# A change to a kernel

A Trainium2 kernel in raw Bass. Each change is traced through the code before it is run; then its result is given, and at the end why.

## The inputs

From the reference program:

~~~python
kernel_name = 'mk_flamingo_gated_d2_seqx_r8_9b69f9'
~~~

The reference program's inputs, by name, type and shape:

~~~text
x: float32 [32, 64, 128]
ctx_1024: float32 [32, 64, 128]
g_xattn: float32 [2]
g_ffn: float32 [2]
L0_xattn_Wq: float32 [128, 128]
L0_xattn_bq: float32 [128]
L0_xattn_Wk: float32 [128, 128]
L0_xattn_bk: float32 [128]
L0_xattn_Wv: float32 [128, 128]
L0_xattn_bv: float32 [128]
L0_xattn_Wo: float32 [128, 128]
L0_xattn_bo: float32 [128]
L0_ffn_Wr: float32 [128, 8]
L0_ffn_W1: float32 [8, 128, 512]
L0_ffn_b1: float32 [8, 512]
L0_ffn_W2: float32 [8, 512, 128]
L0_ffn_b2: float32 [8, 128]
L1_xattn_Wq: float32 [128, 128]
L1_xattn_bq: float32 [128]
L1_xattn_Wk: float32 [128, 128]
L1_xattn_bk: float32 [128]
L1_xattn_Wv: float32 [128, 128]
L1_xattn_bv: float32 [128]
L1_xattn_Wo: float32 [128, 128]
L1_xattn_bo: float32 [128]
L1_ffn_w_gate: float32 [352, 128]
L1_ffn_w_up: float32 [352, 128]
L1_ffn_w_down: float32 [128, 352]
~~~

## The kernel

This version passes the check below. Parts that the changes do not touch are left out, as marked.

~~~python
from contextlib import ExitStack
import numpy as np
import concourse.bass as bass
from concourse import mybir
F32 = mybir.dt.float32
I32 = mybir.dt.int32
ALU = mybir.AluOpType
ACT = mybir.ActivationFunctionType
AX = mybir.AxisListType.X
P = 128
B, S, D = 32, 64, 128
TILES = B * S // P
H, HD = 16, 8
E, FF, TOPK = 8, 512, 2
# ... lines 15 to 17 left out
BLK = 16
FINE = 2.0 ** 22
EPS = 1e-5
G4 = TILES // 4
PAIRS = TILES // 2
RPT = 2
MOE_TILES = (B * TOPK + E * (RPT - 1)) // RPT
SLOTS = RPT * MOE_TILES
NCOL = max(B, MOE_TILES)
# ... lines 27 to 30 left out
ROWS = B + SPARE
RADIX = 64
RPC = 4
CODES = SLOTS // RPC
CODE_MAX = RADIX ** RPC - 1
TOP4 = 4
_COLS = [
    ("ident", P), ("wk0", D), ("wk0r", D), ("wq0", D), ("wq0r", D), ("cos", S), ("sin", S), ("wv0", D),
    ("bias0", 4), ("gate", 4), ("half", TILES),
    ("wo0", 2 * D), ("bv_col", 32), ("wo_t", D), ("wr", E), ("iota_e", E), ("iota_s", SLOTS), ("spare", SLOTS), ("iota_j", MOE_TILES), ("before_b", B), ("ones", P),
    ("bcol", 1), ("before_e", E), ("upto_e", E), ("b2", D),
    ("dft", P), ("wq1", D), ("wk1", D), ("wv1", D), ("bias1", 3), ("heads", 15 * H), ("idft_p", P), ("idft_r", P),
# ... lines 43 to 51 left out
class Steps:
# ... lines 53 to 56 left out
    def did(self, ins):
        ins.then_inc(self.sem, 1)
        self.n += 1
        return ins
    def mark(self, ins):
        self.did(ins)
# ... lines 63 to 65 left out
    def settle(self):
        self.eng.wait_ge(self.sem, self.base + self.n)
    def step(self, ins):
        self.did(ins)
        self.settle()
def build(nc, a):
    with ExitStack() as ctx:
        def sb(name, cols, dt=F32):
            return ctx.enter_context(nc.sbuf_tensor("s_" + name, [P] + list(cols), dt))
        x = sb("x", [TILES, D])
        xn = sb("xn", [TILES, D])
        xt = sb("xt", [ROWS * S])
        ctxS = sb("ctxT", [ROWS * S])
        ctxN = sb("ctxN", [TILES, D])
        par = sb("par", [NPAR])
        wall = sb("wall", [E, WEXP])
        region = sb("region", [28480])
        small = sb("small", [2000])
        ps = ctx.enter_context(nc.psum_tensor("ps", [P, 8, 512], F32))
# ... lines 85 to 96 left out
        def pc(name, parts=P):
            lo, hi = COL[name]
            return par[0:parts, lo:hi]
# ... lines 100 to 116 left out
        ctxF = carve(8192, TILES * P)
# ... lines 118 to 120 left out
        wB = carve(17424, SLOTS)
        NW = 2 * MT * P + MLP
        NB_W = NW // BLK
        wnat, wv, wm, wd_ = (carve(19712 + NW * i, NW) for i in range(4))
        wguT, wdT = carve(24320, 2 * MT * P), carve(25088, MT, D)
        xf, qf = carve(10240, TILES * P), carve(12288, B, 2, DFT)
# ... lines 127 to 132 left out
        gx = carve(26880, TILES // 2, H, HD)
        of1, of2 = carve(10240, TILES, P), carve(12288, TILES, P)
# ... lines 135 to 139 left out
        stats, mv, ve, rstd = sm(TILES, 6), sm(TILES, 2), sm(TILES), sm(TILES)
        negmean, shift, spare = sm(TILES), sm(TILES), sm(1)
        tg, b64 = sm(4), sm(3)
        mx = [sm(H) for _ in range(2)]
        pooled, lg, lmax, lidx, lidf = sm(B), sm(E), sm(8), sm(8).bitcast(mybir.dt.uint32), sm(2)
        ld, le, lw = sm(1), sm(1), sm(2)
        ls = sm(1)
        oh, mem, wt, wtT = sm(2, E), sm(E), sm(E), sm(B)
        tcol, tend, base2, rank = sm(NCOL), sm(MOE_TILES), sm(E), sm(E)
        slot_t, slot_k, ohs, ohb, ohw = sm(2, E), sm(2), sm(2, SLOTS), sm(SLOTS), sm(SLOTS)
        pk, pk1, packed, experts = sm(SLOTS), sm(CODES), sm(CODES).bitcast(I32), sm(MOE_TILES).bitcast(I32)
# ... lines 151 to 153 left out
        wmx, wsc, win = sm(NB_W), sm(NB_W), sm(NB_W)
        xmx, xsc, xin = ([sm(4 * D // BLK) for _ in range(2)] for _ in range(3))
        NH = MLP // BLK
        hmx, hsc, hin = ([sm(2 * NH) for _ in range(3)] for _ in range(3))
        assert taken[0] <= 2000, taken[0]
# ... lines 159 to 165 stand in the diff
        x2_tr x2_done xn_c xf_done xf_used q_done q_used pp_done hs_done hs_read hs_turned cf_ready corr_done corr_read
        dve_c lead_ready lead_exp lags_ready lags_turned gx_ready g_done of_done of_ready
        y1_done y1_ready o_done x3_done
        xn_d xv_done xm_done xd_done xq_done xqt_done xqt_used gu_done sg_done hh_done hv_done hm_done hd_done hq_done ht_done ht_used dn_done x4_done out_done dve_d""".split()
        m = {n: ctx.enter_context(nc.semaphore(n)) for n in names}
# ... lines 171 to 173 left out
        scale = float(HD) ** -0.5
        ln = {"pool": 0}
        def ln_stats(dve, st, g0, g1):
            for t in range(g0, g1):
                st.did(dve.bn_stats(stats[:, t, :], x[:, t, :]))
            st.settle()
            for t in range(g0, g1):
                st.did(dve.bn_aggr(mv[:, t, :], stats[:, t, :]))
            st.settle()
            dve.tensor_scalar(negmean[:, g0:g1], mv[:, g0:g1, 0], -1.0, None, ALU.mult).then_inc(m["ve_ready"], 1)
            dve.tensor_scalar(ve[:, g0:g1], mv[:, g0:g1, 1], EPS, None, ALU.add).then_inc(m["ve_ready"], 1)
        def normalise(eng, g0, g1, done, nth):
            eng.wait_ge(m["rstd_ready"], nth)
            for t in range(g0, g1):
                if eng is nc.scalar:
                    ins = eng.activation(xn[:, t, :], x[:, t, :], ACT.Identity, bias=shift[:, t:t + 1], scale=rstd[:, t:t + 1])
                else:
                    ins = eng.tensor_scalar(xn[:, t, :], x[:, t, :], rstd[:, t:t + 1], shift[:, t:t + 1], ALU.mult, ALU.add)
                ins.then_inc(done, 1)
        def powers(pool, g0, g1):
            ln["pool"] += 1
            pool.wait_ge(m["ve_ready"], 2 * ln["pool"])
            pool.tensor_tensor(rstd[:, g0:g1], ve[:, g0:g1], pc("half")[:, g0:g1], ALU.pow).then_inc(m["pow_done"], 1)
            pool.wait_ge(m["pow_done"], ln["pool"])
            pool.tensor_tensor(shift[:, g0:g1], negmean[:, g0:g1], rstd[:, g0:g1], ALU.mult).then_inc(m["rstd_ready"], 1)
        def blocks(z):
            return z.rearrange("p (n k) -> p n k", k=BLK)
        def spread(z, nblk):
            return z.unsqueeze(2).broadcast_to([P, nblk, BLK])
        def fp4_scale(eng, st, src, nblk, amax, sc, inv, v):
            st.step(eng.tensor_reduce(amax, blocks(src), AX, ALU.max, apply_absolute_value=True))
            st.step(eng.tensor_scalar(sc, amax, FINE / 6.0, FINE * 1e-12, ALU.mult, ALU.max))
            st.step(eng.reciprocal(inv, sc))
            return fp4_shrunk(eng, blocks(v), blocks(src), spread(inv, nblk))
        def fp4_shrunk(eng, out, src, inv):
            return eng.scalar_tensor_tensor(out, src, 1.0 - 2.0 ** -24, inv, ALU.mult, ALU.mult)
        def fp4_off(eng, out, mag, z):
            return eng.scalar_tensor_tensor(out, mag, 1.5, z, ALU.max, ALU.subtract)
        def fp4_round(eng, st, v, mag, diff):
            st.step(fp4_off(eng, diff, mag, v))
            return fp4_off(eng, diff, mag, diff)
        def fp4_unscale(eng, diff, sc, nblk, out):
            return eng.tensor_tensor(blocks(out), blocks(diff), spread(sc, nblk), ALU.mult)
        @block.sync
        def _(sp):
            xs = a["x"].rearrange("(t u) s d -> (u s) t d", u=2)
            sp.dma_start(par[:, 0:NPAR_A], a["par"][:, 0:NPAR_A]).then_inc(m["ld_par"], 16)
            for h in range(2):
                cols, ts = slice(B * S // 2 * h, B * S // 2 * (h + 1)), slice(TILES // 2 * h, TILES // 2 * (h + 1))
# ... lines 223 to 226 left out
            for e in range(E):
                sp.dma_start(wall[:, e, :], a["wall"][e]).then_inc(m["ld_wall"], 16)
            sp.wait_ge(m["x1_done"], TILES)
            sp.dma_start(wnat, a["ffn"]).then_inc(m["ld_ffn"], 16)
            sp.wait_ge(m["ld_wall"], 16 * E)
            sp.wait_ge(m["experts_ready"], 1)
            def feed(j):
                e = sp.value_load(experts[0:1, j:j + 1], min_val=0, max_val=E - 1)
# ... lines 235 to 237 left out
            for j in range(MOE_TILES):
# ... lines 239 to 245 left out
        def _(pool):
# ... lines 247 to 250 left out
            pool.memset(xt[:, B * S:ROWS * S], 0.0).then_inc(m["spare_zero"], 1)
            def bias_rows():
                pool.wait_ge(m["ld_rest"], 16)
                pool.tensor_copy(bvrep, pc("bv_col")[:, H:H + 1].broadcast_to([P, P])).then_inc(m["bias_rows"], 1)
                pool.tensor_copy(borow, pc("ident")[:, H:H + 1].broadcast_to([P, P])).then_inc(m["bias_rows"], 1)
            def head_blocks(g):
# ... lines 257 to 259 left out
                for j in range(8):
                    pool.tensor_scalar(kbd[g % 2][:, j, :], cols, hmask[:, j:j + 1], None, ALU.mult).then_inc(m["kbd_done"], 1)
            pool.wait_ge(m["hmask_ready"], 2)
            for r in range(2 * G4):
                if r == 2:
                    powers(pool, 0, 8)
                    powers(pool, 8, 16)
                pool.wait_ge(m["rope_half"], 2 * (r + 1))
                dst = (kT if r < G4 else qT)[:, 8 * (r % G4):8 * (r % G4) + 8, :]
                pool.tensor_tensor(dst, rt[r % 2][0], rt[r % 2][1], ALU.add).then_inc(m["rope_sum"], 1)
                if r == 3:
                    bias_rows()
            def bias_added(g):
                pool.wait_ge(m["xn_a_late" if g >= 2 else "xn_a"], 4 * (g % 2) + 4)
                pool.wait_ge(m["bias_ready"], 1)
                pool.tensor_tensor(x[:, 4 * g:4 * g + 4, :], x[:, 4 * g:4 * g + 4, :],
                                   bout.unsqueeze(1).broadcast_to([P, 4, D]), ALU.add).then_inc(m["x_biased"], 1)
            bias_added(0)
            bias_added(1)
            head_blocks(2)
            bias_added(2)
            bias_added(3)
# ... lines 282 to 294 stand in the diff
                    code = pool.value_load(packed[0:1, i:i + 1], min_val=0, max_val=CODE_MAX)
                    rows = [((code // RADIX ** k) % RADIX).with_bounds(min_val=0, max_val=ROWS - 1) for k in range(RPC)]
                    for j in (2 * i, 2 * i + 1):
                        if j >= 4:
                            pool.wait_ge(m["h_done"], j - 3)
                        for k in range(RPT):
# ... lines 301 to 314 stand in the diff
                if q == 6:
                    powers(pool, 0, 4)
                pool.wait_ge(m["of_done"], 2 * q + 2)
                pool.tensor_tensor(of1[:, 2 * q:2 * q + 2, :], of1[:, 2 * q:2 * q + 2, :], of2[:, 2 * q:2 * q + 2, :],
                                   ALU.add).then_inc(m["of_ready"], 1)
# ... lines 320 to 322 left out
            powers(pool, 4, 8)
            powers(pool, 8, 12)
            x_unscale(0)
            powers(pool, 12, 16)
            x_unscale(1)
            for q in range(PAIRS + 1):
# ... lines 329 to 335 left out
                if g < G4 and q % 2 == 1:
                    x_unscale(g)
        @block.scalar
        def _(act):
            def preload(function):
                act.activation(spare, pc("gate")[:, 0:1], function).then_inc(m["preloaded"], 1)
# ... lines 342 to 345 left out
            act.activation(tg, pc("gate"), ACT.Tanh).then_inc(m["gates"], 1)
# ... lines 347 to 353 left out
            def x_transposed(g):
                act.wait_ge(m["tr1"], g + 1)
                act.copy(xt[:, 512 * g:512 * g + 512], ps[:, 6 + g % 2, :]).then_inc(m["tr1_used"], 1)
# ... lines 357 to 360 left out
            normalise(act, 0, TILES // 2, m["xn_a"], 1)
            x_transposed(0)
            x_transposed(1)
            def second_blocks(first):
# ... lines 365 to 367 left out
                for j in range(first, first + 4):
# ... lines 369 to 387 left out
                act.copy(anT[t % 2], ps[:, 6 + t % 2, 2 * P:3 * P]).then_inc(m["at_copied"], 1)
            exponent(0)
            for t in range(TILES):
                probs_turned(t)
                if t + 1 < TILES:
# ... lines 393 to 400 stand in the diff
                act.copy(ctxF[:, 512 * g:512 * g + 512], ps[:, 4 + g % 2, :]).then_inc(m["cf_used"], 1)
            def tokens_turned(g):
                act.wait_ge(m["tr2"], g + 1)
                act.copy(xt[:, 512 * g:512 * g + 512], ps[:, 6 + g % 2, :]).then_inc(m["tr2_used"], 1)
            for h in range(2):
                for g in (2 * h, 2 * h + 1):
                    context_turned(g)
                for g in (2 * h, 2 * h + 1):
                    tokens_turned(g)
            act.wait_ge(m["ld_ready"], 1)
            act.activation(le[0:B], ld[0:B], ACT.Exp).then_inc(m["le_ready"], 1)
            for g in range(2 * G4):
                act.wait_ge(m["kv_done"], g + 1)
                rows = slice(8 * (g % G4), 8 * (g % G4) + 8)
                plain, swapped = (kf, kfs) if g < G4 else (vf, vfs)
                src = ps[:, 6 + g % 2, :].rearrange("p (b c s) -> p b c s", c=2, s=DFT)
                act.copy(plain[:, rows], src)
# ... lines 418 to 426 stand in the diff
                    ins = act.activation(hg[j % 3][:, c, :], ps[:, j % 3, RPT * S * c:RPT * S * (c + 1)], ACT.Gelu,
                                         bias=wbuf[j % 6][:, FF + FC * D + c:FF + FC * D + c + 1])
                ins.then_inc(m["hg_done"], 1)
# ... lines 430 to 435 stand in the diff
                act.copy(dst, ps[:, 6 + g % 2, 0:MT * P]).then_inc(m["wq_used"], 1)
            def x_turned(g):
                act.wait_ge(m["xf_done"], g + 1)
                act.copy(xf[:, 512 * g:512 * g + 512], ps[:, 2 * (g % 2), :]).then_inc(m["xf_used"], 1)
# ... lines 440 to 450 left out
            def turn_gx(k):
                act.wait_ge(m["lags_turned"], k + 1)
                if k:
                    act.wait_ge(m["g_done"], 4 * k)
                act.copy(gx, ps[:, 6, 0:P].rearrange("p (t h) -> p t h", h=H).unsqueeze(3).broadcast_to([P, TILES // 2, H, HD])
                         ).then_inc(m["gx_ready"], 1)
# ... lines 457 to 469 stand in the diff
            q_turned(2)
            q_turned(3)
            preload(ACT.Exp)
            heads_turned(0)
# ... lines 474 to 488 left out
            def magnitude(q):
# ... lines 490 to 492 left out
                act.activation(hm[q % 2], hh[q % 2].rearrange("p a n -> p (a n)"), ACT.Abs, scale=FINE).then_inc(m["hm_done"], 1)
            def x_magnitude(g):
                act.wait_ge(m["xv_done"], g + 1)
                if g >= 2:
# ... lines 497 to 512 stand in the diff
                if q + 1 < PAIRS:
                    silu(q + 1)
                if q < PAIRS:
                    magnitude(q)
                if g < G4 and q % 2 == 0:
# ... lines 518 to 524 left out
        def _(dve):
            st = Steps(dve, m["dve_a"])
# ... lines 527 to 529 left out
            dve.tensor_reduce(hsum, pc("ident").rearrange("p (h d) -> p h d", d=HD), AX, ALU.add).then_inc(m["hmask_ready"], 1)
            dve.wait_ge(m["hmask_ready"], 1)
            dve.tensor_tensor(hmask, hsum[:, 0:8], hsum[:, 8:H], ALU.add).then_inc(m["hmask_ready"], 1)
            for r in range(2 * G4):
                if r == 2:
                    for h in range(2):
                        dve.wait_ge(x_sem[h], 16)
                        ln_stats(dve, st, 8 * h, 8 * h + 8)
                col = COL["bias0"][0] + (2 if r < G4 else 0)
# ... lines 539 to 541 left out
                for j, table in enumerate(("cos", "sin")):
                    dve.scalar_tensor_tensor(
                        rt[r % 2][j], ps[:, 2 * (r % 2) + j, :].rearrange("p (b s) -> p b s", s=S), par[:, col + j:col + j + 1],
                        pc(table).unsqueeze(1).broadcast_to([P, 8, S]), ALU.add, ALU.mult).then_inc(m["rope_half"], 1)
                if r in (2, 5):
                    dve.wait_ge(m["rope_sum"], 1)
                    dve.wait_ge(m["hmask_ready"], 2)
                    for j in range(0 if r == 2 else 4, 4 if r == 2 else 8):
                        dve.tensor_scalar(kbd[0][:, j, :], kT[:, 0:8, :].rearrange("p b s -> p (b s)"), hmask[:, j:j + 1], None,
                                          ALU.mult).then_inc(m["kbd_first"], 1)
                if r == 3:
                    normalise(dve, TILES // 2, TILES, m["xn_a_late"], 2)
# ... lines 554 to 557 left out
            def row_max(t):
                dve.wait_ge(m["s_done"], t + 1)
                dve.tensor_reduce(mx[t % 2], scores(t % 2), AX, ALU.max).then_inc(m["mx_done"], 1)
            def subtract(t):
# ... lines 562 to 564 left out
                else:
                    dve.wait_ge(m["rope_sum"], 2 * G4 - 1 + t)
                dve.tensor_tensor(ssub[t % 2], scores(t % 2), mx[t % 2].unsqueeze(2).broadcast_to([P, H, S]),
                                  ALU.subtract).then_inc(m["s_sub"], 1)
            def inverse_sums(t):
                dve.wait_ge(m["pv_done"], t + 1)
                dve.reciprocal(rl[t % 2], values_out(t % 2)[:, :, HD]).then_inc(m["rl_done"], 1)
            def divide(t):
                dve.wait_ge(m["rl_done"], t + 1)
                dve.tensor_tensor(an[t % 2].rearrange("p (h d) -> p h d", d=HD), values_out(t % 2)[:, :, 0:HD],
                                  rl[t % 2].unsqueeze(2).broadcast_to([P, H, HD]), ALU.mult).then_inc(m["an_done"], 1)
            def add_out(t):
                dve.wait_ge(m["y_done"], t + 1)
                dve.wait_ge(m["x_biased"], t // 4 + 1)
                dve.scalar_tensor_tensor(x[:, t, :], ps[:, 6 + t % 2, 3 * P:4 * P], tg[:, 0:1], x[:, t, :],
                                         ALU.mult, ALU.add).then_inc(m["x1_done"], 1)
# ... lines 581 to 584 left out
            dve.tensor_scalar(bout, ps[:, 4, 0:D], tg[:, 0:1], None, ALU.mult).then_inc(m["bias_ready"], 1)
            row_max(1)
            subtract(1)
            for t in range(TILES):
                if t + 2 < TILES:
                    row_max(t + 2)
                inverse_sums(t)
                if t + 2 < TILES:
                    subtract(t + 2)
# ... lines 594 to 621 stand in the diff
            sr.step(dve.tensor_tensor(ld[0:B], lmax[0:B, 1:2], lmax[0:B, 0:1], ALU.subtract))
            dve.sem_inc(m["ld_ready"], 1)
            for k in range(2):
                sr.did(dve.tensor_scalar(oh[0:B, k, :], pc("iota_e", B), lidf[0:B, k:k + 1], None, ALU.is_equal))
            sr.settle()
            dve.wait_ge(m["le_ready"], 1)
            sr.did(dve.tensor_tensor(mem[0:B], oh[0:B, 0, :], oh[0:B, 1, :], ALU.add))
            sr.step(dve.tensor_scalar(ls[0:B], le[0:B], 1.0, None, ALU.add))
            sr.step(dve.reciprocal(lw[0:B, 0:1], ls[0:B]))
            sr.step(dve.tensor_tensor(lw[0:B, 1:2], le[0:B], lw[0:B, 0:1], ALU.mult))
            sr.step(dve.tensor_scalar(wt[0:B], oh[0:B, 0, :], lw[0:B, 0:1], None, ALU.mult))
            dve.scalar_tensor_tensor(wt[0:B], oh[0:B, 1, :], lw[0:B, 1:2], wt[0:B], ALU.mult, ALU.add).then_inc(m["route_in"], 1)
            dve.wait_ge(m["route_mm"], 2)
            sr.did(dve.tensor_copy(rank[0:B], ps[0:B, 2, 0:E]))
            sr.did(dve.tensor_copy(wtT[0:E], ps[0:E, 3, 0:B]))
# ... lines 637 to 667 stand in the diff
                dve.wait_ge(m["kv_used"], G4 * (n + 1))
                for c, z in enumerate(pair):
                    dve.tensor_scalar(z[:, :, c, 0], z[:, :, c, 0], b64[:, 1 + n:2 + n], None, ALU.add).then_inc(m["kv_biased"], 1)
            def rows_of(i):
                code = dve.value_load(packed[0:1, i:i + 1], min_val=0, max_val=CODE_MAX)
                return [((code // RADIX ** k) % RADIX).with_bounds(min_val=0, max_val=ROWS - 1) for k in range(RPC)]
            def collect(j, rows):
# ... lines 675 to 677 left out
                for k, b in enumerate(rows):
                    row = acc[:, bass.ds(b, 1), :].rearrange("p a s -> p (a s)")
                    w = wB[:, RPT * j + k:RPT * j + k + 1]
                    dve.scalar_tensor_tensor(row, ps[:, 4 + j % 2, S * k:S * k + S], w, row, ALU.mult, ALU.add).then_inc(m["acc_done"], 1)
            rows = rows_of(0)
            for i in range(CODES):
                collect(2 * i, rows[0:RPT])
# ... lines 685 to 690 stand in the diff
                return z[:, 4 * g:4 * g + 4, :].rearrange("p t d -> p (t d)")
            def moe_out(g):
                dve.wait_ge(m["x2_tr"], g + 1)
                dve.scalar_tensor_tensor(group(x, g), ps[:, 4 + g % 2, :], tg[:, 1:2], group(x, g),
                                         ALU.mult, ALU.add).then_inc(m["x2_done"], 1)
                dve.wait_ge(m["x2_done"], g + 1)
                ln_stats(dve, dc, 4 * g, 4 * g + 4)
            def products(g):
                rows = slice(8 * g, 8 * g + 8)
                dve.wait_ge(m["q_used"], g + 1)
                dc.step(dve.tensor_scalar(qf[:, rows, 0, 0], qf[:, rows, 0, 0], b64[:, 0:1], None, ALU.add))
                dve.wait_ge(m["kv_biased"], 2)
                for z, k in ((pp, kf), (pq, kfs)):
                    dve.tensor_tensor(z[:, rows].rearrange("p b c s -> p (b c s)"), qf[:, rows].rearrange("p b c s -> p (b c s)"),
                                      k[:, rows].rearrange("p b c s -> p (b c s)"), ALU.mult).then_inc(m["pp_done"], 1)
            def best_lags(k):
# ... lines 707 to 709 left out
                for b in range(2):
                    dc.did(dve.max(v8[:, b, :], corr[:, b, :]))
                dc.settle()
                for b in range(2):
                    dc.did(dve.max_index(i8[:, b, :], v8[:, b, :], corr[:, b, :]))
                dve.tensor_tensor(d4, v8[:, :, 0:TOP4], v8[:, :, 0:1].broadcast_to([P, 2, TOP4]), ALU.subtract).then_inc(m["lead_ready"], 1)
                dc.settle()
                dc.step(dve.tensor_copy(i4f, i8[:, :, 0:TOP4]))
                dc.did(dve.tensor_tensor(eq, pc("iota_t").unsqueeze(1).unsqueeze(1).broadcast_to([P, 2, TOP4, S]),
                                         i4f.unsqueeze(3).broadcast_to([P, 2, TOP4, S]), ALU.is_equal))
                dve.wait_ge(m["lead_exp"], k + 1)
                dc.step(dve.tensor_reduce(s4, e4, AX, ALU.add))
                dc.step(dve.reciprocal(s4, s4))
                dc.step(dve.tensor_tensor(w4, e4, s4.unsqueeze(2).broadcast_to([P, 2, TOP4]), ALU.mult))
                dc.step(dve.tensor_tensor(eq, eq, w4.unsqueeze(3).broadcast_to([P, 2, TOP4, S]), ALU.mult))
                if k:
                    dve.wait_ge(m["lags_turned"], k)
                dve.tensor_reduce(gw, eq.rearrange("p b k s -> p b s k"), AX, ALU.add).then_inc(m["lags_ready"], 1)
            def roll_values(q):
# ... lines 729 to 731 left out
                for z, (o, v) in enumerate(((of1, vf), (of2, vfs))):
                    dve.tensor_tensor(o[:, 2 * q:2 * q + 2, :], gps[:, :, z, :],
                                      v[:, 4 * q:4 * q + 4].rearrange("p (t u) c s -> p t (u c s)", t=2), ALU.mult).then_inc(m["of_done"], 1)
            def bias_added(g):
                dve.wait_ge(m["bo_scaled"], 1)
                dve.wait_ge(m["xn_c"], 4 * g + 4)
                dve.tensor_tensor(x[:, 4 * g:4 * g + 4, :], x[:, 4 * g:4 * g + 4, :],
                                  bo1g.unsqueeze(1).broadcast_to([P, 4, D]), ALU.add).then_inc(m["bo_added"], 1)
            for g in range(G4):
                moe_out(g)
            dve.tensor_scalar(bo1g, pc("bo1"), tg[:, 2:3], None, ALU.mult).then_inc(m["bo_scaled"], 1)
            for g in range(G4):
# ... lines 744 to 751 left out
            def attention_out(g):
                dve.wait_ge(m["bo_added"], g + 1)
                dve.wait_ge(m["o_done"], g + 1)
                dve.scalar_tensor_tensor(group(x, g), ps[:, 3, :], tg[:, 2:3], group(x, g), ALU.mult, ALU.add).then_inc(m["x3_done"], 1)
            def x_stats(g):
                dve.wait_ge(m["x3_done"], g + 1)
                ln_stats(dve, dd, 4 * g, 4 * g + 4)
            def x_scale(g):
                u = g % 2
                dve.wait_ge(m["xn_d"], 4 * g + 4)
                if g >= 2:
                    dve.wait_ge(m["xqt_done"], g - 1)
                fp4_scale(dve, dd, xn[:, 4 * g:4 * g + 4, :].rearrange("p t d -> p (t d)"), 4 * D // BLK,
# ... lines 765 to 768 left out
            def pair_step(q):
                u, w, n3 = q % 2, (q - 1) % 2, q % 3
                first, second = q < PAIRS, 1 <= q <= PAIRS
                if first:
                    dve.wait_ge(m["sg_done"], q + 1)
                    dve.tensor_tensor(hh[u], sg[u], ps[:, 3:5, 0:MLP], ALU.mult).then_inc(m["hh_done"], 1)
                if second:
                    dve.wait_ge(m["hm_done"], q)
                    dd.step(fp4_off(dve, hd[w], hm[w], hh[w].rearrange("p a n -> p (a n)")))
                    fp4_off(dve, hd[w], hm[w], hd[w]).then_inc(m["hd_done"], 1)
                if first:
# ... lines 780 to 783 left out
                    k = dd.mark(dve.tensor_reduce(hmx[n3], blocks(flat), AX, ALU.max, apply_absolute_value=True))
                if q >= 3:
                    finish(q - 3)
                if first:
                    dd.after(k)
                    dd.step(dve.tensor_scalar(hsc[n3], hmx[n3], FINE / 6.0, FINE * 1e-12, ALU.mult, ALU.max))
                    dd.step(dve.reciprocal(hin[n3], hsc[n3]))
                    fp4_shrunk(dve, blocks(flat), blocks(flat), spread(hin[n3], 2 * NH)).then_inc(m["hv_done"], 1)
            def finish(q):
                dve.wait_ge(m["dn_done"], q + 1)
                both = x[:, 2 * q:2 * q + 2, :].rearrange("p t d -> p (t d)")
                dve.scalar_tensor_tensor(both, ps[:, 7, 0:2 * D], tg[:, 3:4], both, ALU.mult, ALU.add).then_inc(m["x4_done"], 1)
# ... lines 796 to 810 left out
            for q in range(PAIRS + 3):
                g = q // 2 + 2
                pair_step(q)
                if g < G4:
                    (x_scale if q % 2 == 0 else x_round)(g)
        @block.tensor
        def _(pe):
            mm, tr = pe.matmul, pe.transpose
            ident = pc("ident")
            pe.wait_ge(m["ld_par"], 16)
            pe.wait_ge(m["ld_ctx0"], 16)
            def project(r):
                src = ctxT if r < G4 else shaped(xt[:, 0:B * S], (B, S))
                cols = src[:, 8 * (r % G4):8 * (r % G4) + 8, :].rearrange("p b s -> p (b s)")
                if r >= 2:
                    pe.wait_ge(m["rope_half"], 2 * (r - 1))
                w = ("wk0", "wk0r") if r < G4 else ("wq0", "wq0r")
                mm(ps[:, 2 * (r % 2), :], pc(w[0]), cols, start=True, stop=True)
                mm(ps[:, 2 * (r % 2) + 1, :], pc(w[1]), cols, start=True, stop=True).then_inc(m["proj"], 1)
            def values(r):
                if r >= 2:
                    pe.wait_ge(m["v_used"], 2 * (r - 1))
                for k in range(4):
                    for half in range(2):
                        ins = mm(ps[S * half:S * half + S, 4 + r % 2, D * k:D * k + D], ctxT[:, 4 * r + k, :], pc("wv0"),
# ... lines 836 to 851 left out
            for h in range(2):
                for g in (2 * h, 2 * h + 1):
# ... lines 854 to 856 left out
                    turn(g, xn, 6 + g % 2, m["tr1"])
                for g in (2 * h, 2 * h + 1):
                    pe.wait_ge(m["tr1_used"], g + 1)
                    project(G4 + g)
# ... lines 861 to 863 left out
            def keys_queries(t):
# ... lines 865 to 871 left out
                pe.wait_ge(m["rope_sum"], G4 + g + 1)
                if t >= 2:
                    pe.wait_ge(m["s_sub"], t - 1)
                else:
                    pe.wait_ge(m["rope_half"], 4 * G4 - 2 + 2 * t)
                for n in range(4):
# ... lines 878 to 880 left out
                    ins = mm(ps[S * row:S * row + S, 2 * (t % 2) + half, :], qT[rows, 2 * t + row, :],
# ... lines 882 to 894 left out
            def weigh_values(t):
                pe.wait_ge(m["pt_done"], 2 * t + 2)
                if t >= 2:
                    pe.wait_ge(m["x1_done"], t - 1)
                else:
                    pe.wait_ge(m["tr1_used"], G4)
                n = 2 * (HD + 1)
                for c in range(8):
                    for row in range(2):
                        ins = mm(ps[S * row:S * row + S, 6 + t % 2, n * c:n * c + n], pT[t % 2][:, c, S * row:S * row + S],
# ... lines 905 to 909 left out
            def project_out(t):
                pe.wait_ge(m["at_copied"], t + 1)
                mm(ps[:, 6 + t % 2, 3 * P:4 * P], anT[t % 2], pc("wo_t"), start=True, stop=True).then_inc(m["y_done"], 1)
            keys_queries(0)
            pe.wait_ge(m["ld_rest"], 16)
            pe.wait_ge(m["v_used"], 4 * G4)
            pe.wait_ge(m["bias_rows"], 2)
            mm(ps[:, 4, 0:D], bvrep, pc("wo_t"), start=True, stop=False)
            mm(ps[:, 4, 0:D], borow, pc("wo0")[:, 0:D], start=False, stop=True).then_inc(m["bias_product"], 1)
            keys_queries(1)
            for t in range(TILES):
                turn_probs(t)
                if t + 2 < TILES:
# ... lines 923 to 928 left out
            turn_output(TILES - 1)
            project_out(TILES - 1)
            pe.wait_ge(m["ld_ctxn"], 16)
            def context_to_frequency(g):
                if g >= 2:
                    pe.wait_ge(m["cf_used"], g - 1)
                for k in range(4):
                    ins = mm(ps[:, 4 + g % 2, P * k:P * k + P], ctxN[:, 4 * g + k, :], pc("dft"), start=True, stop=True)
                ins.then_inc(m["cf_done"], 1)
            def turn_tokens(g):
                pe.wait_ge(m["xn_b_late" if g >= 2 else "xn_b"], 4 * (g % 2) + 4)
                if g >= 2:
                    pe.wait_ge(m["tr2_used"], g - 1)
                turn(g, xn, 6 + g % 2, m["tr2"])
            def context_kv(n):
                pe.wait_ge(m["cf_used"], G4)
                if n >= 2:
# ... lines 946 to 964 stand in the diff
            tr(ps[0:E, 3, 0:B], wt[0:B], pc("ident", B)[:, 0:B]).then_inc(m["route_mm"], 1)
# ... lines 966 to 979 stand in the diff
                w = wbuf[j % 6]
                pe.wait_ge(w_sem[j % 6], 16 * (j // 6 + 1))
                pe.wait_ge(m["xg_done"], RPT * (j + 1))
                if j >= 3:
                    pe.wait_ge(m["hg_done"], j - 2)
                for c in range(FC):
                    ins = mm(ps[:, j % 3, RPT * S * c:RPT * S * (c + 1)], w[:, P * c:P * c + P], xg[j % 4], start=True, stop=True)
                ins.then_inc(m["h_done"], 1)
            def second(j):
# ... lines 989 to 992 left out
                for c in range(FC):
                    ins = mm(ps[:, 4 + j % 2, 0:RPT * S], w[:, FF + D * c:FF + D * c + D], hg[j % 3][:, c, :],
# ... lines 995 to 998 left out
            for j in range(MOE_TILES):
                if j + 2 < MOE_TILES:
# ... lines 1001 to 1003 left out
            for g in range(3):
                if g == 2:
                    pe.wait_ge(m["wq_used"], 1)
                for k in range(MT):
                    if g < 2:
                        ins = tr(ps[:, 6 + g % 2, P * k:P * k + P], wv[:, P * (MT * g + k):P * (MT * g + k) + P], ident)
                    else:
                        n = min(P, MLP - P * k)
                        lo = 2 * MT * P + P * k
                        ins = tr(ps[0:n, 6, P * k:P * k + P], wv[:, lo:lo + n], ident)
                ins.then_inc(m["wq_tr"], 1)
            pe.wait_ge(m["acc_done"], SLOTS)
            for g in range(G4):
# ... lines 1017 to 1021 left out
            def to_frequency(g):
                pe.wait_ge(m["xn_c"], 4 * g + 4)
                if g >= 2:
                    pe.wait_ge(m["xf_used"], g - 1)
                for k in range(4):
                    ins = mm(ps[:, 2 * (g % 2), P * k:P * k + P], xn[:, 4 * g + k, :], pc("dft"), start=True, stop=True)
                ins.then_inc(m["xf_done"], 1)
            def queries(g):
# ... lines 1030 to 1032 left out
                mm(ps[:, 2 * (g % 2) + 1, :], pc("wq1"), xf[:, 512 * g:512 * g + 512], start=True, stop=True).then_inc(m["q_done"], 1)
            def sum_heads(g):
                pe.wait_ge(m["pp_done"], 2 * g + 2)
                if g == 0:
                    pe.wait_ge(m["x2_done"], G4)
                if g == 2:
                    pe.wait_ge(m["hs_read"], 1)
                for k in range(4):
                    t = (4 * g + k) % 8
                    lo = COL["heads"][0] + H * (7 - t)
                    for n, z in enumerate((pp, pq)):
                        b = 2 * (4 * g + k)
                        ins = mm(ps[:, 4 + n, 0:P], par[:, lo:lo + P], z[:, b:b + 2].rearrange("p b c s -> p (b c s)"),
# ... lines 1046 to 1048 left out
            def correlate(h):
# ... lines 1050 to 1057 left out
                for n, w in enumerate(("idft_p", "idft_r")):
                    ins = mm(ps[:, 7, 0:P], cfT[:, n, :], pc(w), start=(n == 0), stop=(n == 1))
# ... lines 1060 to 1079 left out
            def spectrum(q):
# ... lines 1081 to 1083 left out
                for k in range(2):
                    ins = mm(ps[:, q % 2, 2 * P * k:2 * P * k + 2 * P], gx[:, (2 * q + k) % 8].rearrange("p h d -> p (h d)"),
                             pc("dft_g"), start=True, stop=True)
                ins.then_inc(m["g_done"], 1)
            def out_product(g):
                pe.wait_ge(m["of_ready"], 2 * g + 2)
                for k in range(4):
                    ins = mm(ps[:, 2, P * k:P * k + P], of1[:, 4 * g + k, :], pc("wo1"), start=True, stop=True)
                ins.then_inc(m["y1_done"], 1)
            def out_tokens(g):
# ... lines 1094 to 1096 left out
                mm(ps[:, 3, :], pc("idft_o"), y1.rearrange("p a b -> p (a b)"), start=True, stop=True).then_inc(m["o_done"], 1)
# ... lines 1098 to 1111 left out
            for g in range(2, G4):
# ... lines 1113 to 1121 left out
            def gate_up(t):
# ... lines 1123 to 1125 left out
                else:
                    pe.wait_ge(m["x3_done"], G4)
                for n in range(2):
                    ins = mm(ps[:, 1 + 2 * n + t % 2, 0:MLP], xqT[(t // 4) % 2][:, P * (t % 4):P * (t % 4) + P], wguT[:, MT * P * n:MT * P * n + MLP],
# ... lines 1130 to 1140 left out
            def down(q):
# ... lines 1142 to 1144 left out
                for t in range(2):
                    for k in range(MT):
                        n = min(P, MLP - P * k)
                        ins = mm(ps[:, 7, D * t:D * t + D], hT[q % 2][0:n, t, k, :], wdT[0:n, k, :], start=(k == 0), stop=(k == MT - 1))
# ... lines 1149 to 1163 left out
def _constants():
# ... lines 1165 to 1177 left out
    c["iota_e"] = np.tile(np.arange(E), (P, 1))
    c["iota_s"] = np.tile(np.arange(SLOTS), (P, 1))
    c["spare"] = np.tile(np.arange(SLOTS) % RPT, (P, 1))
    c["iota_j"] = np.tile(np.arange(MOE_TILES), (P, 1))
# ... lines 1182 to 1201 left out
    g1 = np.concatenate([cos, cos])
    g1[DFT] = alt
# ... lines 1204 to 1263 left out
~~~

## The check

Each version is built for the chip and then run in the instruction-level simulator with its race detector on. The run must end, and the outputs must be finite and agree with the reference within bounds. A version can fail by a data race, a semaphore race, a deadlock, NaN or inf, wrong values, a read of memory that it has not written, or a refusal by the build. The simulator fills memory that was never written with NaN and refuses most reads of bytes that still belong to an earlier tile. The race detector takes semaphore waits and drains, with what follows from them, as order. Queue order serves between TensorE's matmuls and transposes, except in the row-tile case below; on another engine it does not order a compute instruction's write after an earlier compute instruction's read, whatever the distance. It also counts as data races, when nothing orders them, two engines on one PSUM bank and 32-partition quadrant, reads included; two matmuls from different row tiles of one tiling mode into one bank and quadrant; and two Pool instructions in which different Q7 cores both read or both write the same 16 partitions, the cores being counted from each operand's start partition. A wait on an engine's compute instruction covers its earlier compute instructions. Most reads of SBUF or PSUM bytes last written under another tensor's name are refused, padding included.

## Change 1, to the kernel above

~~~diff
--- before.py
+++ after.py
@@ -159,7 +159,7 @@
         names = """ld_par ld_x0 ld_x1 ld_ctx0 ld_ctx1 ld_rest ld_ctxn ld_wall ld_ffn kbd_first kbd_second kbd_done spare_zero vbd_zero vbd_half hmask_ready bias_rows bias_product bias_ready x_biased gates preloaded
         ve_ready pow_done rstd_ready xn_a xn_a_late dve_a proj rope_half rope_sum v_done v_used tr1 tr1_used
         s_done mx_done s_sub exp_done tp_done pt_done pv_done rl_done an_done at_done at_copied y_done x1_done
-        xn_b xn_b_late tr2 tr2_used pooled_ready route_mm route_in dve_r ld_ready le_ready experts_ready packed_ready acc_ready
+        xn_b xn_b_late tr2 tr2_used pool_sums pooled_ready route_mm route_in dve_r ld_ready le_ready experts_ready packed_ready acc_ready
         cf_done cf_used kv_done kv_used kv_biased
         w0 w1 w2 w3 w4 w5 xg_done h_done hg_done y2_done acc_done
         wsc_ready wabs_ready wv_ready wm_ready wq_ready wq_tr wq_used bo_scaled bo_added
@@ -282,13 +282,8 @@
             head_blocks(3)
             powers(pool, 0, 8)
             powers(pool, 8, 12)
-            powers(pool, 12, 16)
-            pool.wait_ge(m["wsc_ready"], 1)
-            pool.tensor_tensor(blocks(wv), blocks(wnat), spread(win, NB_W), ALU.mult).then_inc(m["wv_ready"], 1)
-            pool.wait_ge(m["wabs_ready"], 1)
-            pool.tensor_tensor(blocks(wm), blocks(wm), spread(win, NB_W), ALU.mult).then_inc(m["wm_ready"], 1)
-            pool.wait_ge(m["wm_ready"], 1)
-            pool.tensor_scalar(wm, wm, FINE, 1.5, ALU.mult, ALU.max).then_inc(m["wm_ready"], 1)
+            powers(pool, 12, 15)
+            powers(pool, 15, 16)
             pool.wait_ge(m["packed_ready"], 1)
             def gather(first, last):
                 for i in range(first, last):
@@ -301,14 +296,25 @@
                             b = rows[RPT * (j % 2) + k]
                             pool.tensor_copy(xg[j % 4][:, S * k:S * k + S], xt[:, bass.ds(b * S, S)]).then_inc(m["xg_done"], 1)
             gather(0, 6)
+            pool.wait_ge(m["wsc_ready"], 1)
+            pool.tensor_tensor(blocks(wv), blocks(wnat), spread(win, NB_W), ALU.mult).then_inc(m["wv_ready"], 1)
+            gather(6, 7)
+            pool.wait_ge(m["wabs_ready"], 1)
+            pool.tensor_tensor(blocks(wm), blocks(wm), spread(win, NB_W), ALU.mult).then_inc(m["wm_ready"], 1)
+            gather(7, 8)
+            pool.wait_ge(m["wm_ready"], 1)
+            pool.tensor_scalar(wm, wm, FINE, 1.5, ALU.mult, ALU.max).then_inc(m["wm_ready"], 1)
+            gather(8, 10)
             pool.wait_ge(m["wv_ready"], 1)
             pool.wait_ge(m["wm_ready"], 2)
             pool.tensor_tensor(wd_, wm, wv, ALU.subtract).then_inc(m["wm_ready"], 1)
+            gather(10, 11)
             pool.wait_ge(m["wm_ready"], 3)
             pool.tensor_tensor(wd_, wm, wd_, ALU.subtract).then_inc(m["wm_ready"], 1)
-            gather(6, CODES)
+            gather(11, 12)
             pool.wait_ge(m["wm_ready"], 4)
             fp4_unscale(pool, wd_, wsc, NB_W, wv).then_inc(m["wq_ready"], 1)
+            gather(12, CODES)
             for g in range(G4):
                 powers(pool, 4 * g, 4 * g + 4)
             for q in range(PAIRS):
@@ -393,8 +399,9 @@
                     exponent(t + 1)
                 if t >= 1:
                     output_turned(t - 1)
+                if 11 <= t < 15:
+                    normalise(act, 2 * (t - 11), 2 * (t - 11) + 2, m["xn_b"], 3)
             output_turned(TILES - 1)
-            normalise(act, 0, 8, m["xn_b"], 3)
             act.wait_ge(m["x1_done"], TILES)
             def context_turned(g):
                 act.wait_ge(m["cf_done"], g + 1)
@@ -418,9 +425,6 @@
                 for c in range(2):
                     ins = act.copy(swapped[:, rows, 1 - c], src[:, :, c])
                 ins.then_inc(m["kv_used"], 1)
-                if g == 1:
-                    act.wait_ge(m["ld_ffn"], 16)
-                    act.activation(wm, wnat, ACT.Abs).then_inc(m["wabs_ready"], 1)
             def gelu(j):
                 act.wait_ge(m["h_done"], j + 1)
                 for c in range(FC):
@@ -430,6 +434,9 @@
             preload(ACT.Gelu)
             for j in range(MOE_TILES):
                 gelu(j)
+                if j == 6:
+                    act.wait_ge(m["ld_ffn"], 16)
+                    act.activation(wm, wnat, ACT.Abs).then_inc(m["wabs_ready"], 1)
             for g in range(3):
                 act.wait_ge(m["wq_tr"], g + 1)
                 dst = wdT.rearrange("p c d -> p (c d)") if g == 2 else wguT[:, MT * P * g:MT * P * (g + 1)]
@@ -457,13 +464,13 @@
             def y1_turned(g):
                 act.wait_ge(m["y1_done"], g + 1)
                 act.copy(y1.rearrange("p a b -> p (a b)"), ps[:, 2, :]).then_inc(m["y1_ready"], 1)
-            normalise(act, 0, 4, m["xn_c"], 6)
-            normalise(act, 4, 8, m["xn_c"], 7)
+            normalise(act, 0, 4, m["xn_c"], 7)
+            normalise(act, 4, 8, m["xn_c"], 8)
             x_turned(0)
-            normalise(act, 8, 12, m["xn_c"], 8)
+            normalise(act, 8, 12, m["xn_c"], 9)
             x_turned(1)
             q_turned(0)
-            normalise(act, 12, 16, m["xn_c"], 9)
+            normalise(act, 12, 16, m["xn_c"], 10)
             x_turned(2)
             q_turned(1)
             x_turned(3)
@@ -497,16 +504,16 @@
                     act.wait_ge(m["xd_done"], g - 1)
                 act.activation(qm[g % 2], qv[g % 2], ACT.Abs, scale=FINE).then_inc(m["xm_done"], 1)
             y1_turned(2)
-            normalise(act, 0, 4, m["xn_d"], 10)
+            normalise(act, 0, 4, m["xn_d"], 11)
             y1_turned(3)
-            normalise(act, 4, 8, m["xn_d"], 11)
+            normalise(act, 4, 8, m["xn_d"], 12)
             x_magnitude(0)
             preload(ACT.Silu)
-            normalise(act, 8, 12, m["xn_d"], 12)
+            normalise(act, 8, 12, m["xn_d"], 13)
             turned_x(0)
             x_magnitude(1)
             silu(0)
-            normalise(act, 12, 16, m["xn_d"], 13)
+            normalise(act, 12, 16, m["xn_d"], 14)
             turned_x(1)
             for q in range(PAIRS + 1):
                 g = q // 2 + 2
@@ -594,28 +601,22 @@
                 divide(t)
                 if t >= 1:
                     add_out(t - 1)
-                if t in (9, 13):
-                    g0, g1 = (0, 8) if t == 9 else (8, 12)
+                if t in (9, 13, 15):
+                    g0, g1 = {9: (0, 8), 13: (8, 12), 15: (12, 15)}[t]
                     dve.wait_ge(m["x1_done"], g1)
                     ln_stats(dve, st, g0, g1)
+            normalise(dve, 8, 12, m["xn_b_late"], 4)
             add_out(TILES - 1)
             dve.wait_ge(m["x1_done"], TILES)
-            ln_stats(dve, st, 12, TILES)
+            ln_stats(dve, st, TILES - 1, TILES)
             sr = Steps(dve, m["dve_r"])
             sr.step(dve.tensor_scalar(b64, pc("bias1"), float(S), None, ALU.mult))
-            normalise(dve, 8, 12, m["xn_b_late"], 4)
-            normalise(dve, 12, TILES, m["xn_b_late"], 5)
-            for g in range(G4):
-                dve.wait_ge(m["tr2_used"], g + 1)
-                dve.tensor_reduce(pooled[:, 8 * g:8 * g + 8], xt[:, 512 * g:512 * g + 512].rearrange("p (b s) -> p b s", s=S),
-                                  AX, ALU.add).then_inc(m["pooled_ready"], 1)
-            dve.wait_ge(m["ld_ffn"], 16)
-            sr.step(dve.tensor_reduce(wmx, blocks(wnat), AX, ALU.max, apply_absolute_value=True))
-            sr.step(dve.tensor_scalar(wsc, wmx, FINE / 6.0, FINE * 1e-12, ALU.mult, ALU.max))
-            sr.step(dve.reciprocal(win, wsc))
-            dve.tensor_scalar(win, win, 1.0 - 2.0 ** -24, None, ALU.mult).then_inc(m["wsc_ready"], 1)
+            normalise(dve, 12, TILES - 1, m["xn_b_late"], 5)
+            normalise(dve, TILES - 1, TILES, m["xn_b_late"], 6)
+            dve.wait_ge(m["pool_sums"], 1)
+            dve.tensor_copy(pooled, ps[:, 0, 0:B]).then_inc(m["pooled_ready"], 1)
             dve.wait_ge(m["route_mm"], 1)
-            sr.step(dve.tensor_scalar(lg[0:B], ps[0:B, 0, 0:E], 1.0 / S, None, ALU.mult))
+            sr.step(dve.tensor_scalar(lg[0:B], ps[0:B, 1, 0:E], 1.0 / S, None, ALU.mult))
             sr.step(dve.max(lmax[0:B], lg[0:B]))
             sr.step(dve.max_index(lidx[0:B], lmax[0:B], lg[0:B]))
             sr.did(dve.tensor_copy(lidf[0:B], lidx[0:B, 0:2]))
@@ -637,31 +638,33 @@
             sr.step(dve.tensor_scalar(tcol[0:E], ps[0:E, 1, 0:NCOL], 1.0 / RPT, (RPT - 1) / (2.0 * RPT), ALU.mult, ALU.add))
             dve.tensor_scalar(tcol[0:E], tcol[0:E], 1.5 * 2 ** 23, 1.5 * 2 ** 23, ALU.add, ALU.subtract).then_inc(m["route_in"], 1)
             dve.wait_ge(m["route_mm"], 3)
-            sr.did(dve.tensor_tensor(tend[0:E], ps[0:E, 5, 0:MOE_TILES], pc("iota_j", E), ALU.is_le))
+            dve.tensor_tensor(tend[0:E], ps[0:E, 5, 0:MOE_TILES], pc("iota_j", E), ALU.is_le).then_inc(m["route_in"], 1)
             sr.step(dve.scalar_tensor_tensor(base2[0:B], ps[0:B, 4, 0:E], float(RPT), rank[0:B], ALU.mult, ALU.add))
             for k in range(2):
                 sr.did(dve.tensor_tensor(slot_t[0:B, k, :], oh[0:B, k, :], base2[0:B], ALU.mult))
             sr.settle()
             sr.step(dve.tensor_reduce(slot_k[0:B], slot_t[0:B], AX, ALU.add))
+            dve.wait_ge(m["route_mm"], 4)
+            dve.tensor_scalar(experts[0:1], ps[0:1, 3, 0:MOE_TILES], float(E - 1), None, ALU.min).then_inc(m["experts_ready"], 1)
             for k in range(2):
                 sr.did(dve.tensor_scalar(ohs[0:B, k, :], pc("iota_s", B), slot_k[0:B, k:k + 1], None, ALU.is_equal))
             sr.settle()
             sr.did(dve.tensor_tensor(ohb[0:B], ohs[0:B, 0, :], ohs[0:B, 1, :], ALU.add))
             sr.step(dve.tensor_scalar(ohw[0:B], ohs[0:B, 0, :], lw[0:B, 0:1], None, ALU.mult))
             dve.scalar_tensor_tensor(ohw[0:B], ohs[0:B, 1, :], lw[0:B, 1:2], ohw[0:B], ALU.mult, ALU.add).then_inc(m["route_in"], 1)
-            dve.wait_ge(m["route_mm"], 4)
-            sr.did(dve.tensor_copy(wB, ps[:, 1, 0:SLOTS]))
+            dve.wait_ge(m["route_mm"], 5)
             sr.step(dve.scalar_tensor_tensor(pk[0:1], ps[0:1, 0, 0:SLOTS], 0.0, pc("spare", 1), ALU.is_equal, ALU.mult))
             sr.step(dve.scalar_tensor_tensor(pk[0:1], ps[0:1, 0, 0:SLOTS], float(NONE), pk[0:1], ALU.add, ALU.add))
-            dve.tensor_scalar(experts[0:1], ps[0:1, 0, SLOTS:SLOTS + MOE_TILES], float(E - 1), None, ALU.min).then_inc(m["experts_ready"], 1)
             slot = pk[0:1].rearrange("p (j k) -> p j k", k=RPC)
             high = slot[:, :, RPC - 1]
             for k in reversed(range(RPC - 1)):
                 sr.step(dve.scalar_tensor_tensor(pk1[0:1], high, float(RADIX), slot[:, :, k], ALU.mult, ALU.add))
                 high = pk1[0:1]
             dve.tensor_copy(packed[0:1], pk1[0:1]).then_inc(m["packed_ready"], 1)
+            sr.did(dve.tensor_copy(wB, ps[:, 1, 0:SLOTS]))
             dve.tensor_copy(acc[:, 0:B, :], ps[:, 2, 0:B].unsqueeze(2).broadcast_to([P, B, S])).then_inc(m["acc_ready"], 1)
             dve.memset(acc[:, B:ROWS, :], 0.0).then_inc(m["acc_ready"], 1)
+            sr.settle()
             dve.wait_ge(m["packed_ready"], 1)
             dve.wait_ge(m["acc_ready"], 2)
             for n, pair in enumerate(((kf, kfs), (vf, vfs))):
@@ -685,6 +688,16 @@
                 ahead = rows_of(i + 1) if i + 1 < CODES else None
                 collect(2 * i + 1, rows[RPT:RPC])
                 rows = ahead
+                if i == 1:
+                    dve.wait_ge(m["ld_ffn"], 16)
+                    sr.did(dve.tensor_reduce(wmx, blocks(wnat), AX, ALU.max, apply_absolute_value=True))
+                if i == 2:
+                    sr.settle()
+                    sr.step(dve.tensor_scalar(wsc, wmx, FINE / 6.0, FINE * 1e-12, ALU.mult, ALU.max))
+                    sr.did(dve.reciprocal(win, wsc))
+                if i == 3:
+                    sr.settle()
+                    dve.tensor_scalar(win, win, 1.0 - 2.0 ** -24, None, ALU.mult).then_inc(m["wsc_ready"], 1)
             dve.wait_ge(m["acc_done"], SLOTS)
             dc = Steps(dve, m["dve_c"])
             def group(z, g):
@@ -946,19 +959,27 @@
                     pe.wait_ge(m["kv_used"], n - 1)
                 mm(ps[:, 6 + n % 2, :], pc("wk1" if n < G4 else "wv1"), ctxF[:, 512 * (n % G4):512 * (n % G4) + 512],
                    start=True, stop=True).then_inc(m["kv_done"], 1)
+            def pool_tokens(first, last):
+                for t in range(first, last):
+                    pe.wait_ge(*((m["xn_b_late"], t - 7) if t >= 8 else (m["xn_b"], t + 1)))
+                    ins = mm(ps[:, 0, 2 * t:2 * t + 2], xn[:, t, :], pc("dft")[:, 0:P:S], start=True, stop=True)
+                return ins
             context_to_frequency(0)
+            pool_tokens(0, 8)
+            turn_tokens(0)
             context_to_frequency(1)
-            pe.wait_ge(m["x1_done"], TILES)
-            turn_tokens(0)
             turn_tokens(1)
+            pool_tokens(8, 15)
+            turn_tokens(2)
             context_to_frequency(2)
+            pool_tokens(15, TILES).then_inc(m["pool_sums"], 1)
             context_to_frequency(3)
-            turn_tokens(2)
             turn_tokens(3)
-            pe.wait_ge(m["pooled_ready"], G4)
-            mm(ps[0:B, 0, 0:E], pooled, pc("wr"), start=True, stop=True).then_inc(m["route_mm"], 1)
+            pe.wait_ge(m["pooled_ready"], 1)
+            mm(ps[0:B, 1, 0:E], pooled, pc("wr"), start=True, stop=True).then_inc(m["route_mm"], 1)
             context_kv(0)
             context_kv(1)
+            context_kv(2)
             pe.wait_ge(m["route_in"], 1)
             mm(ps[0:E, 1, 0:NCOL], mem[0:B], pc("ones", B)[:, 0:NCOL], start=True, stop=True)
             mm(ps[0:B, 2, 0:E], pc("before_b", B), mem[0:B], start=True, stop=True)
@@ -966,14 +987,15 @@
             pe.wait_ge(m["route_in"], 2)
             mm(ps[0:B, 4, 0:E], tcol[0:E, 0:B], pc("before_e", E), start=True, stop=True)
             mm(ps[0:E, 5, 0:MOE_TILES], pc("upto_e", E), tcol[0:E, 0:MOE_TILES], start=True, stop=True).then_inc(m["route_mm"], 1)
-            context_kv(2)
             context_kv(3)
             pe.wait_ge(m["route_in"], 3)
+            mm(ps[0:1, 3, 0:MOE_TILES], pc("ones", E)[:, 0:1], tend[0:E], start=True, stop=True).then_inc(m["route_mm"], 1)
+            context_kv(4)
+            pe.wait_ge(m["route_in"], 4)
             mm(ps[0:1, 0, 0:SLOTS], pc("bcol", B), ohb[0:B], start=True, stop=True)
-            mm(ps[0:1, 0, SLOTS:SLOTS + MOE_TILES], pc("ones", E)[:, 0:1], tend[0:E], start=True, stop=True)
             mm(ps[:, 1, 0:SLOTS], pc("ones", B), ohw[0:B], start=True, stop=True)
             mm(ps[:, 2, 0:B], pc("b2", E), wtT[0:E], start=True, stop=True).then_inc(m["route_mm"], 1)
-            for n in range(4, 2 * G4):
+            for n in range(5, 2 * G4):
                 context_kv(n)
             pe.wait_ge(m["acc_ready"], 1)
             def hidden(j):
~~~

### Trace

1. The hunks, in the diff's order.
- Names: adds semaphore `pool_sums`.
- Pool: `powers(12, 16)` splits into (12, 15) and (15, 16); the fp4 weight work on `wv`, `wm`, `wd_` moves between gathers.
- Scalar: `normalise` of tiles 0 to 7 into `xn` moves into trips 11 to 14; the `wabs_ready` activation moves to after `gelu(6)`; later `nth` values rise by one.
- Vector: statistics at t = 15 for tiles 12 to 14, `normalise(8, 12)` before the last `add_out`, `pooled` copied from PSUM bank 0, logits from bank 1, `experts` from bank 3, `wB` copied later, weight scales inside the MoE loop.
- Tensor: adds `pool_tokens` into bank 0, reorders the turns, removes `pe.wait_ge(m["x1_done"], TILES)`, adds a fifth `route_mm`, moves `context_kv`.

2. Are the `rstd_ready` counts right? Calls of `powers` in order: (0,8), (8,16), (0,8), (8,12), (12,15), (15,16) are 1 to 6; four MoE groups are 7 to 10; the final four are 11 to 14. The waits read 3, 4, 5, 6, then 7 to 10, then 11 to 14. Each Vector `ln_stats` adds 2 to `ve_ready` in the same order: t = 9, 13, 15, then tile 15. The counts agree.

3. Can Scalar's trip 11 stall for ever on `rstd_ready` 3? Vector emits those statistics at t = 9 after `x1_done` 8, and Pool serves them after `head_blocks(3)`. That helper's waits are left out. In the printed lines nothing Pool waits for comes from Scalar's trip 11 or later.

4. Does `normalise` of tiles 0 to 7 read `x` too early? The third `rstd_ready` follows `dve.wait_ge(m["x1_done"], 8)` and the statistics, so tiles 0 to 7 hold their final values of the first cross-attention.

5. Is bank 0 free for `pool_tokens(0, 8)`? Scores use banks `2 * (t % 2) + half`, so tile 14 is the last in banks 0 and 1. Its readers `row_max(14)` and `subtract(14)` stand before `divide(15)` on Vector. The `at_copied` 16 chain that `project_out(15)` waits for leads back through the normalised tile `an`, written by `divide(15)`. A wait on that covers the earlier reads, so bank 0 is clear.

6. What guarded banks 6 and 7? `project_out(t)` writes `ps[:, 6 + t % 2, 3 * P:4 * P]`, and `add_out(t)` reads those columns on Vector, then increments `x1_done`. Tile 14 lies in bank 6 and tile 15 in bank 7, over all 128 partitions. Formerly `pe.wait_ge(m["x1_done"], TILES)` stood before `turn_tokens(0)`, which writes bank 6, and `turn_tokens(1)`, which writes bank 7. That line is gone.

7. Does another wait stand in its place? The Tensor queue now runs `project_out(15)`, the `ld_ctxn` wait, `context_to_frequency(0)` (bank 4, no wait for g < 2), `pool_tokens(0, 8)`, `turn_tokens(0)`, `context_to_frequency(1)`, `turn_tokens(1)`. `pool_tokens(0, 8)` waits for `xn_b` 1 to 8, and the two turns wait for `xn_b` 4 and 8. Scalar makes those increments in trips 11 to 14, and step 4 shows that they depend on `x1_done` 8 only. `weigh_values(15)` waits for `x1_done` 14, which covers `add_out(13)` and no later one.

8. Could the attention chain cover `add_out(14)`? In Vector's trip 15 the order is `divide(15)`, then `add_out(14)`. The chain into `project_out(15)` comes from `divide(15)`, hence covers `add_out(13)` from trip 14 but not `add_out(14)`. `add_out(15)` comes after the loop, statistics for tiles 12 to 14 and four `normalise` instructions. It waits for `y_done` 16, which is the very matmul that Tensor leaves behind before going on.

9. Does a later wait arrive in time? `pool_tokens(8, 15)` waits for `xn_b_late` 1, which follows `add_out(14)` on Vector, but it is issued after `turn_tokens(1)`. `pool_tokens(15, TILES)` waits for `xn_b_late` 8, which follows `add_out(15)`, later still. Scalar's own `x1_done` wait precedes only its `cf_used` copies, first needed by `context_to_frequency(2)`. The body of `turn` is left out; its printed arguments are the tile group, source, bank and completion semaphore, and both calls place their waits outside it.

10. Does the conflict count? By the Trainium skill's PSUM page, a TensorE write and a VectorE read on one bank and quadrant collide even at disjoint columns. Here `turn_tokens(1)` writes bank 7 while `add_out(15)` may still read columns 384 to 511 of it, and a group of four transposes covers the same 512 columns. With `add_out(15)` delayed behind statistics and `normalise`, the overlap is likely in time as well as unordered. `turn_tokens(0)` and `add_out(14)` on bank 6 are unordered too.

11. The routing banks. Bank 3 is rewritten by the `tend` product after `route_in` 3; Vector's `wtT` copy from bank 3 precedes the instruction that gives this increment. Bank 0 is rewritten after `route_in` 4, after `pooled`. `wB` reads bank 1 before the `acc` copy whose `acc_ready` 1 releases `hidden`. These hold.

12. The MoE reordering. `MOE_TILES` is 36 and `CODES` 18. `gather(0, 6)` supplies tiles 0 to 11. Vector gives `wsc_ready` after tile 7, and Scalar gives `wabs_ready` after `gelu(6)`, so Pool's waits are served without a cycle. Pool's first `wm` write waits for `wabs_ready`.

13. Weighing: counts, routing and the MoE order hold. The two turns into banks 6 and 7 have lost their order after `add_out(14)` and `add_out(15)`, on every schedule of the printed waits. The forecast is a data race on PSUM, met before any wrong value could reach an output; the remaining doubt is a wait inside the unseen body of `turn`.

Verdict before the run: it fails with a data race (chance of passing: 5 in 100).

### Result

The version failed with a data race.

~~~text
PsumBankConflict: PSUM bank conflict (core 0): PE WRITE(ps) and the earlier DVE READ(ps) both use PSUM bank 6, partitions 0-31, and nothing orders them: the earlier instruction is DVE instruction #180 and engine PE is only synchronized with DVE instructions through #179.
Prior Instruction I-2708 : DVE TensorScalarPtr wait:S[x_biased]>=4 out=[dt.float32@s_x_set+1792:[[2048, 128], [1, 128]]] in=[dt.float32@ps_set+3456:[[4096, 128], [1, 128]], dt.float32@s_small_set+193:[[2000, 128], [1, 1]], dt.float32@s_x_set+1792:[[2048, 128], [1, 128]]] op0=AluOpType.mult reverse0=False op1=AluOpType.add reverse1=False apply_transpose=False is_tensor_scalar_addr=False is_scalar_tensor_tensor=True is_tensor_tensor_scan=False negate_second_output=False  update:S[x1_done]++1
Current Instruction I-4992 :  PE Matmult wait:S[xn_b]>=4 out=[dt.float32@ps_set+3072:[[4096, 128], [1, 128]]] in=[dt.float32@s_par_set:[[3552, 128], [1, 128]], dt.float32@s_xn_set:[[2048, 128], [1, 128]]] start_tensor_calc=True stop_tensor_calc=True is_transpose=True tile_size=(128, 128) tile_position=(0, 0) 
~~~

## Trying a fix

Steps 6 to 9 found this. The matmul waiting for `xn_b` 4 opens `turn_tokens(0)` at column 0 of bank 6; the DVE read, tile 14 at column 384, is `add_out(14)`, which gives `x1_done` 15. A repair must supply counts 15 and 16 before the turns of banks 6 and 7.

~~~diff
--- before.py
+++ after.py
@@ -953,4 +953,6 @@
                 if g >= 2:
                     pe.wait_ge(m["tr2_used"], g - 1)
+                else:
+                    pe.wait_ge(m["x1_done"], TILES - 1 + g)
                 turn(g, xn, 6 + g % 2, m["tr2"])
             def context_kv(n):
~~~

`x1_done` 15 covers `add_out(14)` before bank 6 is rewritten, and 16 covers `add_out(15)` before bank 7. Later turns follow through `tr2_used`. No cycle arises: before `add_out(15)`, Vector needs only Pool's `rstd_ready` 4 and `y_done` 16, and Tensor issued that product earlier. Both early token sums stay ahead of the full wait. The remaining risk is a second fault that this one hid, in the moved weight work or routing, where overlaps of `carve` and several waits are left out. Chance of passing: 84 in 100.

The patched version failed with a data race.

~~~text
PsumBankConflict: PSUM bank conflict (core 0): PE WRITE(ps) and the earlier Activation READ(ps) both use PSUM bank 6, partitions 0-31, and nothing orders them: the earlier instruction is Activation instruction #116 and engine PE is only synchronized with Activation instructions through #115. Two engines may not access one 2048-byte PSUM bank within the same 32-partition quadrant at the same time, reads included and whether or not their bytes overlap (here partitions 0-127 on Activation and 0-127 on PE): the bank is one single-ported RAM per partition and the hardware does not arbitrate. On trn2 the NEFF runs to completion and NRT reports TRAINIUM_NC_ERROR_TYPE_PSUM_COLLISION (NRT_EXEC_COMPLETED_WITH_ERR, code 1004), a colliding read can return corrupted data and a colliding Activation or DVE write is mostly dropped; measured for every pairing of a PE write, an Activation read or write and a DVE read or write in one block, clean across quadrants and across banks. Order the two with a semaphore wait, or put them on different banks. (neuron-cc's scheduler fences such pairs, in a pass co
~~~

### A second try, on top of the first

The first fault is gone; another that it hid now shows. Tensor's write in bank 6 follows Activation only through #115, while #116 reads that bank. The message is cut before its instruction lines. Likely #115 is `context_turned(3)`, which gives `cf_used` 4, and #116 `tokens_turned(2)`, next in Scalar's order. `context_kv(0)` writes bank 6 after waiting only for `cf_used` 4. Formerly `pooled_ready` 4 stood before it and followed `tr2_used` 4 on Vector. The change takes `pooled` from bank 0, so `pooled_ready` 1 follows neither `tokens_turned(2)` nor `tokens_turned(3)`. `context_kv(1)` has the same gap in bank 7 after `tokens_turned(3)`. The repair must supply `tr2_used` 3 and 4 there. Placed in `context_kv`, the waits leave the logits product ahead of them, as the change intends.

~~~diff
--- before.py
+++ after.py
@@ -960,4 +960,6 @@
                 if n >= 2:
                     pe.wait_ge(m["kv_used"], n - 1)
+                else:
+                    pe.wait_ge(m["tr2_used"], n + 3)
                 mm(ps[:, 6 + n % 2, :], pc("wk1" if n < G4 else "wv1"), ctxF[:, 512 * (n % G4):512 * (n % G4) + 512],
                    start=True, stop=True).then_inc(m["kv_done"], 1)
~~~

`tr2_used` 3 covers the last token copy from bank 6 and 4 the one from bank 7; from n = 2 on, `kv_used` guards both banks. All four turns are issued before these waits, and Scalar's copies precede its `ld_ready` wait, so no cycle arises. The later `route_mm` counts then also carry `xt` to Pool. The remaining risk is `experts_ready`, which now starts the weight feed earlier, into buffers whose overlaps are left out. Chance of passing: 83 in 100.

The patched version passed the check.

The run confirms both added orders together; the patched version was not run on a chip. The first hunk was also run alone, and that run failed on the second fault; the second hunk was not run alone. The second message is cut before its instruction lines, so the names given to #115 and #116 are inferred from the printed order of Scalar's copies; the pass agrees with them. The patch cures the conflicts and keeps the reordering. The turn of tokens into bank 7 gives up its overlap with `add_out(15)`. "Both early token sums stay ahead of the full wait" is false: `pool_tokens(8, 15)` comes after it. "Vector needs only" omits `x_biased` 4. The waits could also stand at the calls.

## Why change 1 failed

By the Trainium skill's PSUM page, a TensorE write and a ScalarE or VectorE read may not overlap in time in one bank and quadrant, even at disjoint columns; on a chip an overlap can end the run with a hardware error and give the read wrong data. The deleted `pe.wait_ge(m["x1_done"], TILES)` kept the turns behind the last `add_out` reads. The replaced `pooled_ready` wait for `G4` kept the context products behind Scalar's token copies.

The trace in hindsight. Steps 6 to 8 decided the first fault: the deleted wait, the `xn_b` chain that does not reach `add_out(14)`, and `add_out(14)` standing after `divide(15)`.

Step 7 is false in "depend on `x1_done` 8 only". The tiles that `normalise` reads need no more than that, but in trip 14 its instructions stand after `output_turned(13)` on Scalar. By the chain that step 5 uses, that copy follows `divide(13)`, and so `add_out(11)`, which gives `x1_done` 12. This still does not reach `add_out(14)` or `add_out(15)`, so the finding stands.

Step 9 is false in "precedes only its `cf_used` copies, first needed by `context_to_frequency(2)`": Scalar's `x1_done` wait precedes the `tr2_used` copies too, and `turn_tokens(2)` needs `tr2_used` 1 earlier. That is still after `turn_tokens(1)`, so the finding stands.

The trace missed the second fault. Step 11 checked the routing banks but did not ask what the old `pooled_ready` wait had ordered for `context_kv(0)` and `context_kv(1)`. The first try closed the gap in bank 7 that step 10 also named, and its run then exposed the missed one.

Steps 3 and 9 leaned on left-out bodies (`head_blocks`, `turn`). The first message settles the doubt over `turn`: no wait inside it covered the read by `add_out(14)`.

To carry over. When a reordering deletes a wait on one engine, or makes it wait for a different producer, list every PSUM bank and every buffer whose last reader or writer that wait covered. Find for each the order that still reaches that very access, or, where it is a compute instruction's, a later compute instruction on its queue, and not merely an earlier one.
